# Cross-attention kernel: queries made further ahead, the values matmuls split over two 64-row halves, and PSUM pools regrouped

A Trainium2 kernel in Tile, reviewed for correctness before it was run.

## The reference

~~~python
import numpy as np
import jax
import jax.numpy as jnp
def _softmax(x, axis=-1):
    return jax.nn.softmax(x, axis=axis)
def _gelu(x):
    return jax.nn.gelu(x, approximate=True)
def _silu(x):
    return jax.nn.silu(x)
def _sigmoid(x):
    return jax.nn.sigmoid(x)
def _layernorm(x, axis=-1, eps=1e-05):
    m = jnp.mean(x, axis=axis, keepdims=True)
    v = jnp.var(x, axis=axis, keepdims=True)
    return (x - m) / jnp.sqrt(v + eps)
def _scatter_add(tgt, idx, src, axis=0):
    return tgt.at[idx].add(src)
def _segment_sum(src, seg, n):
    return jax.ops.segment_sum(src, seg, n)
kernel_name = 'mk_xattn_seq_d1_seqx_r4_d89dcf'
def setup_inputs(seed: int=0):
    np.random.seed(seed)
    _w = jnp.asarray
    def _rec_inputs():
        import jax
        import jax.numpy as jnp
        _rk = jax.random.key(seed)
        x = -0.000125 + 0.9999 * jax.random.normal(jax.random.fold_in(_rk, 1), (8, 256, 1024), jnp.float32)
        _lenS = 256 - jax.random.randint(jax.random.fold_in(_rk, 7), (8,), 0, max(1, 256 // 4) + 1, jnp.int32)
        _lenS2 = 256 - jax.random.randint(jax.random.fold_in(_rk, 8), (8,), 0, max(1, 256 // 4) + 1, jnp.int32)
        _ctx_4096P = jax.random.normal(jax.random.fold_in(_rk, 11), (8, 16, 1024), jnp.float32)
        _ctx_4096c = jax.random.dirichlet(jax.random.fold_in(_rk, 511), 0.3 * jnp.ones((16,), jnp.float32), (8, 256))
        _ctx_4096t = jnp.einsum('bsk,bkd->bsd', _ctx_4096c, _ctx_4096P)
        _ctx_4096t = _ctx_4096t * jax.lax.rsqrt(jnp.mean(jnp.square(_ctx_4096t)) + 1e-12) * 0.953939
        ctx_4096 = 0.000227908 + 0.99994 * (_ctx_4096t + 0.3 * jax.random.normal(jax.random.fold_in(_rk, 611), (8, 256, 1024), jnp.float32))
        _validS = jnp.arange(256)[None, :] < _lenS[:, None]
        _validS2 = jnp.arange(256)[None, :] < _lenS2[:, None]
        _causal = jnp.tril(jnp.ones((256, 256), dtype=bool))
        mask_BxS2_bf1 = jnp.ones((8, 256), dtype=bool)
        return (x, ctx_4096, mask_BxS2_bf1)
    x, ctx_4096, mask_BxS2_bf1 = _rec_inputs()
    def _L0_xattn_setup():
        import jax, jax.numpy as jnp
        import numpy as np
        HIDDEN = 1024
        HEADS = 32
        HEAD_DIM = HIDDEN // HEADS
        LN_EPS = 1e-05
        def _split_heads(x):
            B, S, _ = x.shape
            return x.reshape(B, S, HEADS, HEAD_DIM).transpose(0, 2, 1, 3)
        key = jax.random.key(seed)
        ks = jax.random.split(key, 7)
        B, S, SLOTS = (2, 1024, 128)
        hidden_states = jax.random.normal(ks[0], (B, S, HIDDEN), dtype=jnp.float32)
        memory_keys = jax.random.normal(ks[1], (B, SLOTS, HIDDEN), dtype=jnp.float32)
        memory_values = jax.random.normal(ks[2], (B, SLOTS, HIDDEN), dtype=jnp.float32)
        attention_mask = jnp.ones((B, SLOTS), dtype=jnp.bool_)
        Wq = jax.random.normal(ks[3], (HIDDEN, HIDDEN), dtype=jnp.float32) / np.sqrt(HIDDEN)
        Wout = jax.random.normal(ks[4], (HIDDEN, HIDDEN), dtype=jnp.float32) / np.sqrt(HIDDEN)
        ln_gamma = jnp.ones((HIDDEN,), dtype=jnp.float32)
        ln_beta = jnp.zeros((HIDDEN,), dtype=jnp.float32)
        return dict(hidden_states=hidden_states, memory_keys=memory_keys, memory_values=memory_values, attention_mask=attention_mask, Wq=Wq, Wout=Wout, ln_gamma=ln_gamma, ln_beta=ln_beta)
    _L0_xattn_all = _L0_xattn_setup()
    _L0_xattn_in = {k: v for k, v in _L0_xattn_all.items() if k in ('Wq', 'Wout', 'ln_gamma', 'ln_beta')}
    del _L0_xattn_all
    return {'x': x, 'ctx_4096': ctx_4096, 'mask_BxS2_bf1': mask_BxS2_bf1, 'L0_xattn_Wq': _L0_xattn_in['Wq'], 'L0_xattn_Wout': _L0_xattn_in['Wout'], 'L0_xattn_ln_gamma': _L0_xattn_in['ln_gamma'], 'L0_xattn_ln_beta': _L0_xattn_in['ln_beta']}
def reference(x, ctx_4096, mask_BxS2_bf1, L0_xattn_Wq, L0_xattn_Wout, L0_xattn_ln_gamma, L0_xattn_ln_beta):
    import jax
    import jax.numpy as jnp
    def _L0_xattn_ref(hidden_states, memory_keys, memory_values, attention_mask, Wq, Wout, ln_gamma, ln_beta):
        import jax, jax.numpy as jnp
        import numpy as np
        HIDDEN = 1024
        HEADS = 32
        HEAD_DIM = HIDDEN // HEADS
        LN_EPS = 1e-05
        def _split_heads(x):
            B, S, _ = x.shape
            return x.reshape(B, S, HEADS, HEAD_DIM).transpose(0, 2, 1, 3)
        residual = hidden_states
        mu = jnp.mean(hidden_states, axis=-1, keepdims=True)
        var = jnp.var(hidden_states, axis=-1, keepdims=True)
        x = (hidden_states - mu) * jax.lax.rsqrt(var + LN_EPS) * ln_gamma + ln_beta
        Q = _split_heads(x @ Wq.T)
        K = _split_heads(memory_keys)
        V = _split_heads(memory_values)
        scale = HEAD_DIM ** (-0.5)
        scores = jnp.einsum('bhsd,bhtd->bhst', Q, K) * scale
        mask = attention_mask[:, None, None, :]
        scores = jnp.where(mask, scores, -jnp.inf)
        probs = jax.nn.softmax(scores, axis=-1)
        attn = jnp.einsum('bhst,bhtd->bhsd', probs, V)
        B, _, S, _ = attn.shape
        attn = attn.transpose(0, 2, 1, 3).reshape(B, S, HIDDEN)
        out = attn @ Wout.T
        return residual + out
    x = _L0_xattn_ref(x, ctx_4096, ctx_4096, mask_BxS2_bf1, L0_xattn_Wq, L0_xattn_Wout, L0_xattn_ln_gamma, L0_xattn_ln_beta)
    return x
_drawn_inputs = setup_inputs
def setup_inputs(seed=0):
    import zlib
    import numpy as np
    out = dict(_drawn_inputs(seed))
    spreads = {'L0_xattn_ln_gamma': (1.0, 0.2), 'L0_xattn_ln_beta': (0.0, 0.362)}
    factors = {}
    for name, (base, spread) in spreads.items():
        noise = np.random.default_rng([zlib.crc32(name.encode()), seed]).standard_normal(out[name].shape)
        drawn = base * np.exp(spread * noise) if base else spread * noise
        out[name] = jnp.asarray(drawn.astype(out[name].dtype))
    for name, factor in factors.items():
        out[name] = (out[name] * factor).astype(out[name].dtype)
    return out
~~~

## The kernel before

This version passed the check below.

~~~python
import math
from contextlib import ExitStack
import concourse.bass as bass
import concourse.tile as tile
from concourse import mybir
from concourse.bass import ds, ts
from concourse.masks import make_identity
from concourse._compat import with_exitstack
F32 = mybir.dt.float32
U8 = mybir.dt.uint8
AF = mybir.ActivationFunctionType
ALU = mybir.AluOpType
P = 128
HEADS = 32
LN_EPS = 1e-5
MASKED = 3.0e38
NO_SCORE = 1.0e38
@with_exitstack
def xattn_kernel(
    ctx: ExitStack,
    tc: tile.TileContext,
    x: bass.AP,
    kT: bass.AP,
    v: bass.AP,
    mask: bass.AP,
    wqT: bass.AP,
    woT: bass.AP,
    gamma: bass.AP,
    beta: bass.AP,
    out: bass.AP,
):
    nc = tc.nc
    B, S, D = x.shape
    T = v.shape[1]
    HD = D // HEADS
    NC = D // P
    NQ = NC
    NH = P // HD
    NS = S // P
    NT = T // P
    NO = D // 512
    K = 32
    NA = P // K
    assert NH == 4 and NS == 2 and NT == 2 and S == 256 and T == 256 and NA == 4
    NEG_SCALE = -1.0 / math.sqrt(HD)
    N = B * NQ
    const = ctx.enter_context(tc.tile_pool(name="const", bufs=1))
    xp = ctx.enter_context(tc.tile_pool(name="xp", bufs=2))
    rp = ctx.enter_context(tc.tile_pool(name="rp", bufs=2))
    lnp = ctx.enter_context(tc.tile_pool(name="lnp", bufs=2))
    kvp = ctx.enter_context(tc.tile_pool(name="kvp", bufs=3))
    qp = ctx.enter_context(tc.tile_pool(name="qp", bufs=4))
    atp = ctx.enter_context(tc.tile_pool(name="atp", bufs=16))
    ep = ctx.enter_context(tc.tile_pool(name="ep", bufs=6))
    etp = ctx.enter_context(tc.tile_pool(name="etp", bufs=2))
    ptp = ctx.enter_context(tc.tile_pool(name="ptp", bufs=3))
    op = ctx.enter_context(tc.tile_pool(name="op", bufs=2))
    sm = ctx.enter_context(tc.tile_pool(name="sm", bufs=12))
    PS = bass.MemoryType.PSUM
    ps_s = ctx.enter_context(tc.tile_pool(name="ps_s", bufs=4, space=PS))
    ps_x = ctx.enter_context(tc.tile_pool(name="ps_x", bufs=1, space=PS))
    ps_q = ctx.enter_context(tc.tile_pool(name="ps_q", bufs=1, space=PS))
    ps_v = ctx.enter_context(tc.tile_pool(name="ps_v", bufs=1, space=PS))
    ps_o = ctx.enter_context(tc.tile_pool(name="ps_o", bufs=1, space=PS))
    ident = const.tile([P, P], F32, tag="ident", name="ident")
    make_identity(nc, ident)
    mhalf = const.tile([P, NS], F32, tag="mhalf", name="mhalf")
    nc.gpsimd.memset(mhalf, -0.5)
    ctx.enter_context(tc.manual_schedule())
    xs, ks, vs, rs = {}, {}, {}, {}
    def load_x(b):
        xs[b] = xp.tile([P, NS, D], F32, tag="x", name=f"x_{b}")
        nc.sync.dma_start(xs[b], x[b].rearrange("(c p) d -> p c d", p=P))
    def load_k(n):
        b, g = divmod(n, NQ)
        ks[n] = kvp.tile([P, 2, T], F32, tag="k", name=f"k_{n}")
        nc.sync.dma_start(ks[n], kT[b, ts(g // 2, 2 * P), :].rearrange("(c p) t -> p c t", p=P))
    def load_v(n):
        b, g = divmod(n, NQ)
        vs[n] = kvp.tile([P, NT, 2 * P], F32, tag="v", name=f"v_{n}")
        nc.sync.dma_start(
            vs[n], v[b, :, ts(g // 2, 2 * P)].rearrange("(c p) d -> p c d", p=P)
        )
    def load_res(b, s):
        rs[b, s] = rp.tile([P, D], F32, tag="r", name=f"r_{b}_{s}")
        nc.sync.dma_start(rs[b, s], x[b, ts(s, P), :])
    load_x(0)
    gam = const.tile([P, NC], F32, tag="gam", name="gam")
    bet = const.tile([P, NC], F32, tag="bet", name="bet")
    nc.sync.dma_start(gam, gamma)
    nc.sync.dma_start(bet, beta)
    wq = const.tile([P, NC, D], F32, tag="wq", name="wq")
    mk = const.tile([P, B, T], U8, tag="mk", name="mk")
    wo = const.tile([P, NC, D], F32, tag="wo", name="wo")
    for c in range(NC):
        nc.sync.dma_start(wq[:, c, :], wqT[ts(c, P), :])
    nc.sync.dma_start(mk, mask.to_broadcast([P, B, T]))
    load_k(0)
    load_x(1)
    load_v(0)
    xnTs, qs = {}, {}
    def layernorm(b):
        mv = sm.tile([P, NS, 2], F32, tag="mv", name=f"mv_{b}", bufs=2)
        for s in range(NS):
            st = sm.tile([P, 2, 6], F32, tag="st", name=f"st_{b}_{s}", bufs=4)
            for h in range(2):
                nc.vector.bn_stats(st[:, h, :], xs[b][:, s, ts(h, 512)])
            nc.vector.bn_aggr(mv[:, s, :], st.rearrange("p h k -> p (h k)"))
        ve = sm.tile([P, NS], F32, tag="ve", name=f"ve_{b}", bufs=2)
        nc.vector.tensor_scalar(ve, mv[:, :, 1], LN_EPS, None, ALU.add)
        rstd = sm.tile([P, NS], F32, tag="rstd", name=f"rstd_{b}", bufs=2)
        nc.gpsimd.tensor_tensor(rstd, ve, mhalf, ALU.pow)
        for s in range(NS):
            nc.vector.tensor_scalar(
                xs[b][:, s, :], xs[b][:, s, :], mv[:, s, 0:1], rstd[:, s : s + 1],
                ALU.subtract, ALU.mult,
            )
        xnTs[b] = lnp.tile([P, NC, S], F32, tag="xnT", name=f"xnT_{b}")
    def transpose_x(b, pair):
        pt = ps_x.tile([P, 2, S], F32, tag="px", name=f"px_{b}_{pair}")
        for i in range(2):
            for s in range(NS):
                nc.tensor.transpose(
                    pt[:, i, ts(s, P)], xs[b][:, s, ts(2 * pair + i, P)], ident
                )
        for i in range(2):
            c = 2 * pair + i
            nc.scalar.activation(
                xnTs[b][:, c, :], pt[:, i, :], AF.Identity,
                bias=bet[:, c : c + 1], scale=gam[:, c : c + 1],
            )
    pqs = {}
    def make_q(n):
        b, o = divmod(n, NQ)
        pqs[n] = ps_q.tile([P, S], F32, tag="pq", name=f"pq_{n}")
        for c in range(NC):
            nc.tensor.matmul(
                pqs[n], wq[:, c, ts(o, P)], xnTs[b][:, c, :],
                start=(c == 0), stop=(c == NC - 1),
            )
    def copy_q(n):
        qs[n] = qp.tile([P, S], F32, tag="q", name=f"q_{n}")
        nc.scalar.activation(qs[n], pqs.pop(n), AF.Copy, scale=NEG_SCALE)
    mbs, scs, pTs, pvs, ats, pos = {}, {}, {}, {}, {}, {}
    def mask_bias(b):
        mbs[b] = sm.tile([P, T], F32, tag="mb", name=f"mb_{b}", bufs=2)
        nc.vector.tensor_scalar(mbs[b], mk[:, b, :], 1.0, -MASKED, ALU.subtract, ALU.mult)
    def scores(n):
        scs[n] = [
            ps_s.tile([P, NS, T], F32, tag="sc", name=f"sc_{n}_{j}") for j in range(NH)
        ]
        for s in range(NS):
            for j in range(NH):
                r = slice(j * HD, (j + 1) * HD)
                nc.tensor.matmul(
                    scs[n][j][:, s, :], qs[n][r, ts(s, P)], ks[n - n % 2][r, n % 2, :],
                    start=True, stop=True,
                )
    def softmax(n):
        pss = scs.pop(n)
        eT = etp.tile([P, 2 * NA, NH, NS, K], F32, tag="eT", name=f"eT_{n}")
        es, dens, rdens = {}, {}, {}
        def exps(j):
            e = es[j] = ep.tile([P, NS, T], F32, tag="e", name=f"e_{n}_{j}")
            mn = sm.tile([P, NS], F32, tag="mn", name=f"mn_{n}_{j}")
            den = dens[j] = sm.tile([P, NS], F32, tag="den", name=f"den_{n}_{j}")
            for s in range(NS):
                nc.vector.tensor_tensor_reduce(
                    out=e[:, s, :], in0=pss[j][:, s, :], in1=mbs[n // NQ], scale=1.0,
                    scalar=NO_SCORE, op0=ALU.add, op1=ALU.min, accum_out=mn[:, s : s + 1],
                )
                nc.scalar.activation(
                    e[:, s, :], e[:, s, :], AF.Exp, bias=mn[:, s : s + 1], scale=-1.0,
                    accum_out=den[:, s : s + 1],
                )
        def normalize(j):
            rden = sm.tile([P, NS], F32, tag="rden", name=f"rden_{n}_{j}")
            nc.vector.reciprocal(rden, dens[j])
            for s in range(NS):
                nc.gpsimd.tensor_scalar(
                    es[j][:, s, :], es[j][:, s, :], rden[:, s : s + 1], 1.0,
                    ALU.mult, ALU.mult,
                )
        def blocks(j):
            nc.vector.transpose(
                eT[:, :, j, :, :], es[j].rearrange("p s (b t) -> p b s t", t=K)
            )
        exps(0)
        exps(1)
        normalize(0)
        exps(2)
        normalize(1)
        exps(3)
        normalize(2)
        blocks(0)
        normalize(3)
        blocks(1)
        blocks(2)
        blocks(3)
        pT = pTs[n] = ptp.tile([P, NT, NA, NH, NS, K], F32, tag="pT", name=f"pT_{n}")
        src = eT.rearrange("p (t q) j s k -> p q t (j s k)", t=NT)
        dst = pT.rearrange("p t a j s k -> p a t (j s k)")
        for i in range(NA):
            for a in range(NA):
                q = (a + i) % NA
                nc.sync.dma_start(dst[ts(q, K), a], src[ts(a, K), q])
    def values(n):
        pv = pvs[n] = ps_v.tile([P, NA, NS, K], F32, tag="pv", name=f"pv_{n}")
        pT = pTs.pop(n)
        for t in range(NT):
            for j in range(NH):
                nc.tensor.matmul(
                    pv[j * HD : (j + 1) * HD], vs[n - n % 2][:, t, ds(n % 2 * P + j * HD, HD)],
                    pT[:, t, :, j, :, :],
                    start=(t == 0), stop=(t == NT - 1),
                )
    def copy_at(n):
        at = ats[n] = atp.tile([P, NS, NA, K], F32, tag="at", name=f"at_{n}")
        nc.scalar.copy(at, pvs.pop(n).rearrange("p a s k -> p s a k"))
    def project(m):
        b, i = divmod(m, NQ)
        s, h = divmod(i // 2, NO)
        if i % 2 == 0:
            pos[m // 2] = ps_o.tile([P, 512], F32, tag="po", name=f"po_{b}_{s}_{h}")
        po = pos[m // 2]
        for c in range(4 * (i % 2), 4 * (i % 2) + 4):
            at = ats[b * NQ + c].rearrange("p s a k -> p s (a k)")
            nc.tensor.matmul(
                po, at[:, s, :], wo[:, c, ts(h, 512)],
                start=(c == 0), stop=(c == NC - 1),
            )
    os_ = {}
    def store(m):
        b, i = divmod(m, NQ)
        s, h = divmod(i // 2, NO)
        if h == 0:
            os_[b, s] = op.tile([P, D], F32, tag="o", name=f"o_{b}_{s}")
        o = os_[b, s]
        nc.vector.tensor_tensor(
            o[:, ts(h, 512)], pos.pop(m // 2), rs[b, s][:, ts(h, 512)], ALU.add
        )
        if h == NO - 1:
            nc.sync.dma_start(out[b, ts(s, P), :], o)
    layernorm(0)
    mask_bias(0)
    for pair in range(NC // 2):
        transpose_x(0, pair)
    make_q(0)
    copy_q(0)
    for c in range(NC):
        nc.sync.dma_start(wo[:, c, :], woT[ts(c, P), :])
    make_q(1)
    scores(0)
    copy_q(1)
    softmax(0)
    for n in range(N + 1):
        b, g = divmod(n, NQ)
        m = n - NQ
        if n % 2 == 0 and n + 2 < N:
            load_k(n + 2)
            load_v(n + 2)
        if m >= 0 and m % 4 == 0:
            load_res(m // NQ, m % NQ // 4)
        if g == 6 and b + 2 < B:
            load_x(b + 2)
        if n + 1 < N:
            scores(n + 1)
        if n > 1:
            copy_at(n - 2)
        if m >= 1 and m % 2 == 0:
            store(m - 1)
        if g in (4, 5) and b + 1 < B:
            transpose_x(b + 1, 2 * (g - 4))
        if n + 2 < N:
            make_q(n + 2)
        if g in (4, 5) and b + 1 < B:
            transpose_x(b + 1, 2 * (g - 4) + 1)
        if n + 1 < N:
            softmax(n + 1)
        if n + 2 < N:
            copy_q(n + 2)
        if g == 3 and b + 1 < B:
            layernorm(b + 1)
            mask_bias(b + 1)
        if m >= 0:
            project(m)
        if n > 0:
            values(n - 1)
    copy_at(N - 1)
    for m in range(N - NQ + 1, N):
        if m % 4 == 0:
            load_res(m // NQ, m % NQ // 4)
        project(m)
        if m % 2 == 1:
            store(m)
def kernel(x, ctx_4096, mask_BxS2_bf1, L0_xattn_Wq, L0_xattn_Wout, L0_xattn_ln_gamma, L0_xattn_ln_beta):
    import numpy as np
    import concourse.bacc as bacc
    from concourse.bass_utils import run_bass_kernel_spmd
    x = np.ascontiguousarray(x)
    v = np.ascontiguousarray(ctx_4096)
    arrays = {
        "x": x,
        "kT": np.ascontiguousarray(v.transpose(0, 2, 1)),
        "v": v,
        "mask": np.ascontiguousarray(mask_BxS2_bf1).view(np.uint8)[None],
        "wqT": np.ascontiguousarray(np.asarray(L0_xattn_Wq).T),
        "woT": np.ascontiguousarray(np.asarray(L0_xattn_Wout).T),
        "gamma": np.ascontiguousarray(np.asarray(L0_xattn_ln_gamma).reshape(-1, P).T),
        "beta": np.ascontiguousarray(np.asarray(L0_xattn_ln_beta).reshape(-1, P).T),
    }
    arrays = {f"in_{n}_dram": a for n, a in arrays.items()}
    nc = bacc.Bacc("TRN2", target_bir_lowering=False, num_devices=1)
    args = [
        nc.dram_tensor(n, a.shape, mybir.dt.from_np(a.dtype), kind="ExternalInput").ap()
        for n, a in arrays.items()
    ]
    args.append(nc.dram_tensor("out_0_dram", x.shape, F32, kind="ExternalOutput").ap())
    with tile.TileContext(nc) as tc:
        xattn_kernel(tc, *args)
    r = run_bass_kernel_spmd(nc, [arrays], core_ids=[0])
    return r.results[0]["out_0_dram"]
~~~

## The change

The change cuts the probability shuffle from sixteen DMAs per head group to eight by permuting the key order on the host. It then runs the values product as two 64-row matmul streams, one per half of the query blocks, each in its own PSUM bank. Query projections run up to about ten groups ahead, borrowing the output bank while no projection needs it, and layernorm and transposes move a batch earlier. The transpose tiles share the two value banks so that PSUM still fits in eight banks, and residual loads and stores shrink to 512 columns.

~~~diff
--- before.py
+++ after.py
@@ -40,28 +40,29 @@
     NT = T // P
     NO = D // 512
     K = 32
     NA = P // K
+    NI = T // (2 * K)
+    AHEAD = NQ + 2
     assert NH == 4 and NS == 2 and NT == 2 and S == 256 and T == 256 and NA == 4
     NEG_SCALE = -1.0 / math.sqrt(HD)
     N = B * NQ
     const = ctx.enter_context(tc.tile_pool(name="const", bufs=1))
     xp = ctx.enter_context(tc.tile_pool(name="xp", bufs=2))
     rp = ctx.enter_context(tc.tile_pool(name="rp", bufs=2))
     lnp = ctx.enter_context(tc.tile_pool(name="lnp", bufs=2))
     kvp = ctx.enter_context(tc.tile_pool(name="kvp", bufs=3))
-    qp = ctx.enter_context(tc.tile_pool(name="qp", bufs=4))
+    qp = ctx.enter_context(tc.tile_pool(name="qp", bufs=AHEAD))
     atp = ctx.enter_context(tc.tile_pool(name="atp", bufs=16))
     ep = ctx.enter_context(tc.tile_pool(name="ep", bufs=6))
     etp = ctx.enter_context(tc.tile_pool(name="etp", bufs=2))
-    ptp = ctx.enter_context(tc.tile_pool(name="ptp", bufs=3))
+    ptp = ctx.enter_context(tc.tile_pool(name="ptp", bufs=2))
     op = ctx.enter_context(tc.tile_pool(name="op", bufs=2))
     sm = ctx.enter_context(tc.tile_pool(name="sm", bufs=12))
     PS = bass.MemoryType.PSUM
     ps_s = ctx.enter_context(tc.tile_pool(name="ps_s", bufs=4, space=PS))
-    ps_x = ctx.enter_context(tc.tile_pool(name="ps_x", bufs=1, space=PS))
+    ps_v = ctx.enter_context(tc.tile_pool(name="ps_v", bufs=2, space=PS))
     ps_q = ctx.enter_context(tc.tile_pool(name="ps_q", bufs=1, space=PS))
-    ps_v = ctx.enter_context(tc.tile_pool(name="ps_v", bufs=1, space=PS))
     ps_o = ctx.enter_context(tc.tile_pool(name="ps_o", bufs=1, space=PS))
     ident = const.tile([P, P], F32, tag="ident", name="ident")
     make_identity(nc, ident)
     mhalf = const.tile([P, NS], F32, tag="mhalf", name="mhalf")
@@ -76,15 +77,17 @@
         ks[n] = kvp.tile([P, 2, T], F32, tag="k", name=f"k_{n}")
         nc.sync.dma_start(ks[n], kT[b, ts(g // 2, 2 * P), :].rearrange("(c p) t -> p c t", p=P))
     def load_v(n):
         b, g = divmod(n, NQ)
-        vs[n] = kvp.tile([P, NT, 2 * P], F32, tag="v", name=f"v_{n}")
-        nc.sync.dma_start(
-            vs[n], v[b, :, ts(g // 2, 2 * P)].rearrange("(c p) d -> p c d", p=P)
-        )
-    def load_res(b, s):
-        rs[b, s] = rp.tile([P, D], F32, tag="r", name=f"r_{b}_{s}")
-        nc.sync.dma_start(rs[b, s], x[b, ts(s, P), :])
+        vs[n] = kvp.tile([P, NI, 2 * P], F32, tag="v", name=f"v_{n}")
+        for r in range(2):
+            nc.sync.dma_start(
+                vs[n][ts(r, 2 * K)],
+                v[b, :, ts(g // 2, 2 * P)].rearrange("(i p) d -> p i d", p=2 * K),
+            )
+    def load_res(b, s, h):
+        rs[b, s, h] = rp.tile([P, 512], F32, tag="r", name=f"r_{b}_{s}_{h}")
+        nc.sync.dma_start(rs[b, s, h], x[b, ts(s, P), ts(h, 512)])
     load_x(0)
     gam = const.tile([P, NC], F32, tag="gam", name="gam")
     bet = const.tile([P, NC], F32, tag="bet", name="bet")
     nc.sync.dma_start(gam, gamma)
@@ -116,9 +119,9 @@
                 ALU.subtract, ALU.mult,
             )
         xnTs[b] = lnp.tile([P, NC, S], F32, tag="xnT", name=f"xnT_{b}")
     def transpose_x(b, pair):
-        pt = ps_x.tile([P, 2, S], F32, tag="px", name=f"px_{b}_{pair}")
+        pt = ps_v.tile([P, 2, S], F32, tag="pv", name=f"px_{b}_{pair}")
         for i in range(2):
             for s in range(NS):
                 nc.tensor.transpose(
                     pt[:, i, ts(s, P)], xs[b][:, s, ts(2 * pair + i, P)], ident
@@ -129,11 +132,15 @@
                 xnTs[b][:, c, :], pt[:, i, :], AF.Identity,
                 bias=bet[:, c : c + 1], scale=gam[:, c : c + 1],
             )
     pqs = {}
-    def make_q(n):
+    def make_q(n, second=False):
         b, o = divmod(n, NQ)
-        pqs[n] = ps_q.tile([P, S], F32, tag="pq", name=f"pq_{n}")
+        if second:
+            po = ps_o.tile([P, 512], F32, tag="po", name=f"pq_{n}")
+            pqs[n] = po[:, :S]
+        else:
+            pqs[n] = ps_q.tile([P, S], F32, tag="pq", name=f"pq_{n}")
         for c in range(NC):
             nc.tensor.matmul(
                 pqs[n], wq[:, c, ts(o, P)], xnTs[b][:, c, :],
                 start=(c == 0), stop=(c == NC - 1),
@@ -157,9 +164,9 @@
                     start=True, stop=True,
                 )
     def softmax(n):
         pss = scs.pop(n)
-        eT = etp.tile([P, 2 * NA, NH, NS, K], F32, tag="eT", name=f"eT_{n}")
+        eT = etp.tile([P, 2 * NI, NH, NS, K], F32, tag="eT", name=f"eT_{n}")
         es, dens, rdens = {}, {}, {}
         def exps(j):
             e = es[j] = ep.tile([P, NS, T], F32, tag="e", name=f"e_{n}_{j}")
             mn = sm.tile([P, NS], F32, tag="mn", name=f"mn_{n}_{j}")
@@ -185,8 +192,10 @@
             nc.vector.transpose(
                 eT[:, :, j, :, :], es[j].rearrange("p s (b t) -> p b s t", t=K)
             )
         exps(0)
+        if n > 1:
+            copy_at(n - 2)
         exps(1)
         normalize(0)
         exps(2)
         normalize(1)
@@ -196,28 +205,34 @@
         normalize(3)
         blocks(1)
         blocks(2)
         blocks(3)
-        pT = pTs[n] = ptp.tile([P, NT, NA, NH, NS, K], F32, tag="pT", name=f"pT_{n}")
-        src = eT.rearrange("p (t q) j s k -> p q t (j s k)", t=NT)
-        dst = pT.rearrange("p t a j s k -> p a t (j s k)")
-        for i in range(NA):
-            for a in range(NA):
-                q = (a + i) % NA
-                nc.sync.dma_start(dst[ts(q, K), a], src[ts(a, K), q])
+        move(n, eT)
+    def move(n, eT):
+        pT = pTs[n] = ptp.tile([P, 2, NI, NH, NS, K], F32, tag="pT", name=f"pT_{n}")
+        for a, p in ((0, 0), (2, 1), (1, 1), (3, 0), (0, 1), (2, 0), (1, 0), (3, 1)):
+            r, al = divmod(a, 2)
+            nc.sync.dma_start(
+                pT[ts(2 * r + p, K), al], eT[ts(a, K), ts(p, NI)],
+            )
     def values(n):
-        pv = pvs[n] = ps_v.tile([P, NA, NS, K], F32, tag="pv", name=f"pv_{n}")
+        pvs[n] = [
+            ps_v.tile([P, 2, NS, K], F32, tag="pv", name=f"pv_{n}_{r}") for r in range(2)
+        ]
         pT = pTs.pop(n)
-        for t in range(NT):
+        for i in range(NI):
             for j in range(NH):
-                nc.tensor.matmul(
-                    pv[j * HD : (j + 1) * HD], vs[n - n % 2][:, t, ds(n % 2 * P + j * HD, HD)],
-                    pT[:, t, :, j, :, :],
-                    start=(t == 0), stop=(t == NT - 1),
-                )
+                for r in range(2):
+                    nc.tensor.matmul(
+                        pvs[n][r][j * HD : (j + 1) * HD],
+                        vs[n - n % 2][ts(r, 2 * K), i, ds(n % 2 * P + j * HD, HD)],
+                        pT[ts(r, 2 * K), :, i, j, :, :],
+                        start=(i == 0), stop=(i == NI - 1),
+                    )
     def copy_at(n):
         at = ats[n] = atp.tile([P, NS, NA, K], F32, tag="at", name=f"at_{n}")
-        nc.scalar.copy(at, pvs.pop(n).rearrange("p a s k -> p s a k"))
+        for r, pv in enumerate(pvs.pop(n)):
+            nc.scalar.copy(at[:, :, ts(r, 2), :], pv.rearrange("p a s k -> p s a k"))
     def project(m):
         b, i = divmod(m, NQ)
         s, h = divmod(i // 2, NO)
         if i % 2 == 0:
@@ -228,69 +243,77 @@
             nc.tensor.matmul(
                 po, at[:, s, :], wo[:, c, ts(h, 512)],
                 start=(c == 0), stop=(c == NC - 1),
             )
-    os_ = {}
     def store(m):
         b, i = divmod(m, NQ)
         s, h = divmod(i // 2, NO)
-        if h == 0:
-            os_[b, s] = op.tile([P, D], F32, tag="o", name=f"o_{b}_{s}")
-        o = os_[b, s]
-        nc.vector.tensor_tensor(
-            o[:, ts(h, 512)], pos.pop(m // 2), rs[b, s][:, ts(h, 512)], ALU.add
-        )
-        if h == NO - 1:
-            nc.sync.dma_start(out[b, ts(s, P), :], o)
+        o = op.tile([P, 512], F32, tag="o", name=f"o_{b}_{s}_{h}")
+        nc.vector.tensor_tensor(o, pos.pop(m // 2), rs.pop((b, s, h)), ALU.add)
+        nc.sync.dma_start(out[b, ts(s, P), ts(h, 512)], o)
     layernorm(0)
     mask_bias(0)
     for pair in range(NC // 2):
         transpose_x(0, pair)
     make_q(0)
     copy_q(0)
     for c in range(NC):
         nc.sync.dma_start(wo[:, c, :], woT[ts(c, P), :])
+    load_x(2)
     make_q(1)
     scores(0)
     copy_q(1)
     softmax(0)
-    for n in range(N + 1):
+    made = 2
+    for n in range(N):
         b, g = divmod(n, NQ)
         m = n - NQ
+        new_q = [q for q in range(made, min(n + AHEAD, made + 1 + (b == 0)) + (b > 0)) if q < N]
         if n % 2 == 0 and n + 2 < N:
             load_k(n + 2)
             load_v(n + 2)
-        if m >= 0 and m % 4 == 0:
-            load_res(m // NQ, m % NQ // 4)
-        if g == 6 and b + 2 < B:
-            load_x(b + 2)
+        if m >= 0 and m % 2 == 0:
+            load_res(m // NQ, *divmod(m % NQ // 2, NO))
+        if g == 6 and b + 3 < B:
+            load_x(b + 3)
         if n + 1 < N:
             scores(n + 1)
-        if n > 1:
-            copy_at(n - 2)
+        if n > 0:
+            values(n - 1)
         if m >= 1 and m % 2 == 0:
             store(m - 1)
-        if g in (4, 5) and b + 1 < B:
-            transpose_x(b + 1, 2 * (g - 4))
-        if n + 2 < N:
-            make_q(n + 2)
-        if g in (4, 5) and b + 1 < B:
-            transpose_x(b + 1, 2 * (g - 4) + 1)
+        if n == 2:
+            for pair in range(NC // 2):
+                transpose_x(1, pair)
+        if g in (4, 5) and b + 2 < B:
+            transpose_x(b + 2, 2 * (g - 4))
+        if new_q:
+            make_q(new_q[0])
+        if g in (4, 5) and b + 2 < B:
+            transpose_x(b + 2, 2 * (g - 4) + 1)
         if n + 1 < N:
             softmax(n + 1)
-        if n + 2 < N:
-            copy_q(n + 2)
+        for q in new_q[:1]:
+            copy_q(q)
+        if n == 1:
+            layernorm(1)
+        if g == 3 and b + 2 < B:
+            layernorm(b + 2)
         if g == 3 and b + 1 < B:
-            layernorm(b + 1)
             mask_bias(b + 1)
         if m >= 0:
             project(m)
-        if n > 0:
-            values(n - 1)
+        for q in new_q[1:]:
+            make_q(q, second=True)
+            copy_q(q)
+        made += len(new_q)
+    copy_at(N - 2)
+    values(N - 1)
     copy_at(N - 1)
-    for m in range(N - NQ + 1, N):
-        if m % 4 == 0:
-            load_res(m // NQ, m % NQ // 4)
+    store(N - NQ - 1)
+    for m in range(N - NQ, N):
+        if m % 2 == 0:
+            load_res(m // NQ, *divmod(m % NQ // 2, NO))
         project(m)
         if m % 2 == 1:
             store(m)
 def kernel(x, ctx_4096, mask_BxS2_bf1, L0_xattn_Wq, L0_xattn_Wout, L0_xattn_ln_gamma, L0_xattn_ln_beta):
@@ -298,13 +321,15 @@
     import concourse.bacc as bacc
     from concourse.bass_utils import run_bass_kernel_spmd
     x = np.ascontiguousarray(x)
     v = np.ascontiguousarray(ctx_4096)
+    T = v.shape[1]
+    order = np.arange(T).reshape(T // 64, 2, 32).transpose(1, 0, 2).reshape(T)
     arrays = {
         "x": x,
-        "kT": np.ascontiguousarray(v.transpose(0, 2, 1)),
+        "kT": np.ascontiguousarray(v.transpose(0, 2, 1)[:, :, order]),
         "v": v,
-        "mask": np.ascontiguousarray(mask_BxS2_bf1).view(np.uint8)[None],
+        "mask": np.ascontiguousarray(np.asarray(mask_BxS2_bf1)[:, order]).view(np.uint8)[None],
         "wqT": np.ascontiguousarray(np.asarray(L0_xattn_Wq).T),
         "woT": np.ascontiguousarray(np.asarray(L0_xattn_Wout).T),
         "gamma": np.ascontiguousarray(np.asarray(L0_xattn_ln_gamma).reshape(-1, P).T),
         "beta": np.ascontiguousarray(np.asarray(L0_xattn_ln_beta).reshape(-1, P).T),
~~~

## The check

The check is the build for the chip, then a run in the instruction-level simulator with its race detector on. The run must end, and the outputs must be finite and agree with the reference within bounds. The ways it can end:

A. it passes
B. a data race: two accesses to the same memory (SBUF, PSUM or DRAM) that nothing orders, a PSUM bank conflict among them
C. a semaphore race: a wait that different increments can meet, or an increment or clear that is not ordered with a wait and can change what the wait sees
D. deadlock or hang: instructions wait on each other for ever, whether the build finds the cycle, the simulator stops, or the run times out
E. NaN or inf turns up in an output or on the way
F. wrong values: finite, but they differ from the reference by more than the check allows
G. a read of memory that was never written or still holds another tile's data, or an access out of bounds
H. the build refuses the kernel: no space, an operand or instruction that the hardware rules do not allow, or a check of the builder such as low-precision accumulation
I. the chip stops the program with an error

## The review, before the run

**Capacity.** PSUM is 4 (`ps_s`) + 2 (`ps_v`) + 1 (`ps_q`) + 1 (`ps_o`) = 8 banks, which fits exactly. SBUF is about 195 KiB plus a few KiB for `sm`, below the roughly 208 KiB usable.

**Key permutation.** `order` puts t = 64i + 32p + k at position (p, i, k). `blocks` writes block b = 4p + i. `move` puts query block a = 2r + al on partitions 64r + 32p + k. `load_v` puts t = 64i + (32p + k) on both 64-row halves. Contraction over 64 rows and four values of `i` covers all 256 keys. `copy_at` restores a = 2r + al. The mask uses the same `order`. Values are consistent.

**PSUM flags.** The two row halves write different tiles, hence different banks. The four `j` write different 32-partition quadrants, so `start=(i == 0)` clears nothing that belongs to another group.

**SBUF rotation, in program order.**
- `ptp` with 2: `values(n - 1)` now precedes `softmax(n + 1)`, so two tiles are live.
- `qp` with 10: at most q(n+2)..q(n+10) are live, which is nine.
- `xp`: x_2 takes x_0's slot after its transposes; x_{b+3} takes x_{b+1}'s slot, transposed earlier.
- `lnp`, `kvp`, `rp`, `op`, `atp` (at most 14 of 16) and `mb` all release before reuse.
- Residual keys and the tail, including `store(N - NQ - 1)`, match.

**The shared `pv` tag.** `values(n)` takes two tiles of tag `pv`, which is the whole pool (`bufs=2`). They are released only by `copy_at(n)`, issued inside `softmax(n + 2)` after `exps(0)`. `transpose_x` now takes `ps_v.tile([P, 2, S], F32, tag="pv", ...)` from the same pool.

At n = 2 the order is:
1. `scores(3)`, then `values(1)`: pv_1_0 and pv_1_1 hold both slots.
2. `transpose_x(1, pair)`: px_1_0 needs a slot for its first PE write.
3. `make_q(6)`.
4. `softmax(3)`: `exps(0)`, then `copy_at(1)`, which would free the slots.

The kernel runs under `tc.manual_schedule()`, and its hand interleaving assumes that each engine keeps written order. On ScalarE, the `AF.Identity` activations of px_1_0 come before `copy_at(1)`. They wait for the PE transposes. The transposes wait for a slot, and the slot waits for `copy_at(1)` behind those activations. That is a cycle. The old code had a private `ps_x` bank and no such edge.

The same shape returns at every `g in (4, 5)` with `b + 2 < B`, where `transpose_x(b + 2, ...)` also sits between `values(n - 1)` and `copy_at(n - 1)`. The prelude transposes are safe because no value tiles exist yet.

**The borrowed `po` bank.** `made` runs 2, 4, 6, 8, 10, 12, 14, 16, and n = 7 yields [16], so it is 17. At n = 8, `min(18, 18) + 1` gives `new_q` = [17, 18]. `project(0)` opens the only `po` tile, which stays live until `project(1)` at n = 9 and `store(1)` at n = 10. Then `make_q(18, second=True)` asks for the same slot on PE ahead of `project(1)`. With PE in order this is a second cycle. In batch 0 the borrowing is safe because no projection has begun.

**Least trust.** The n = 2 transposes inside the two-slot `pv` pool come first, and the n = 8 borrowed bank comes second. Only a scheduler free to hoist `copy_at(1)` over the px activations, and `project(1)` over `make_q(18)`, would escape both. The name `manual_schedule` speaks against that. No semaphore is written by hand, and Tile orders the memory accesses it traces, so races are unlikely.

Chances: A 11, B 2, C 1, D 78, E 1, F 2, G 2, H 3, I 0.

Forecast: D

## The result

The version deadlocked.

~~~text
DeadlockException: Deadlock detected!
Tile px_1_0_578 (needed by I-579, InstMatmult from kernel.py::126) is waiting for a slot of tag 'pv' of pool 'ps_v' (bufs=2); all of that tag's slots are held by pv_1_0_544, pv_1_1_545.
If the tiles on a line above must be live at the same time, raise bufs= for their tag or give some of them another tag.
  line 344, in kernel: with tile.TileContext(nc) as tc:
~~~

## The repair

A later version passed the same check. Against the failing version:

~~~diff
--- before.py
+++ after.py
@@ -193,7 +193,7 @@
                 eT[:, :, j, :, :], es[j].rearrange("p s (b t) -> p b s t", t=K)
             )
         exps(0)
-        if n > 1:
+        if n - 2 in pvs:
             copy_at(n - 2)
         exps(1)
         normalize(0)
@@ -267,7 +267,7 @@
     for n in range(N):
         b, g = divmod(n, NQ)
         m = n - NQ
-        new_q = [q for q in range(made, min(n + AHEAD, made + 1 + (b == 0)) + (b > 0)) if q < N]
+        new_q = range(made, min(made + (2 if b == 0 else 1), N))
         if n % 2 == 0 and n + 2 < N:
             load_k(n + 2)
             load_v(n + 2)
@@ -281,6 +281,8 @@
             values(n - 1)
         if m >= 1 and m % 2 == 0:
             store(m - 1)
+        if n == 2 or (g in (4, 5) and b + 2 < B):
+            copy_at(n - 1)
         if n == 2:
             for pair in range(NC // 2):
                 transpose_x(1, pair)
~~~

## Which parts matter

Each of these was run through the same check:

- only the part of the repair at lines 196 to 196 (from `if n > 1:`) of the failing version: deadlocked, as before
- only the part of the repair at lines 270 to 270 (from `new_q = [q for q in range(made, min(n + AHEAD, made + 1 + (b == 0)) + `) of the failing version: deadlocked, as before
- the repair without its part at lines 270 to 270 (from `new_q = [q for q in range(made, min(n + AHEAD, made + 1 + (b == 0)) + `) of the failing version: deadlocked ("DeadlockException: Deadlock detected! / Tile pq_18_1511 (needed by I-1512, InstMatmult from kernel.py::144) is waiting for a slot of tag 'po' of pool 'ps_o' (bufs=1); all of that tag's slots are held by po_0_0_0_1506. / If the tiles on a line above must be live at the same time, raise bufs= for their tag or give some of them another tag.")
- the repair without its part at lines 284 to 284 (from `if n == 2:`) of the failing version: deadlocked, as before

## Why

**The cause.** The change deletes the private transpose bank (`ps_x`, one bank) and puts the transposes into the values pool: `pt = ps_v.tile([P, 2, S], F32, tag="pv", name=f"px_{b}_{pair}")`. That pool has `bufs=2`, and `values(n)` now takes two tiles of the same tag, one per row half. One call of `values` therefore takes the whole tag, and no slot of it is freed until `copy_at` reads the tiles.

**Order at trip n = 2, as the code writes it:**
1. `values(n - 1)` is `values(1)`. Its matmuls write pv_1_0 and pv_1_1, so both slots are taken.
2. `if n == 2:` calls `transpose_x(1, 0)`. The PE transposes need a slot for px_1_0, and two `AF.Identity` activations on ScalarE read the result.
3. `softmax(3)` runs `exps(0)` and then `copy_at(1)`, the only reader of pv_1_0 and pv_1_1.

The waiter, px_1_0, stands before the instruction that frees its holders. The kernel runs under `tc.manual_schedule()`. If ScalarE keeps the written order, `copy_at(1)` stays behind the px_1_0 activations. Those wait for the transposes, and the transposes wait for the slot. The message names this waiter and these two holders. In the old version px had its own bank, so the edge did not exist.

**A second cycle behind it.** `new_q` yields pairs from q2 to q15 over trips 0 to 6. At n = 7 it yields only [16], because `min(17, 18)` is 17. At n = 8 it yields `range(17, 19)`, because `min(18, 18) + 1` is 19. In that trip `project(0)` opens po_0_0_0, and `make_q(18, second=True)` then asks for the only `po` slot. That slot is freed by `store(1)` at n = 10, which needs `project(1)` at n = 9, and both come later in the code.

**The repair, part by part.**
- The lines put in at 284 call `copy_at(n - 1)` before the transposes at n = 2 and at `g in (4, 5)`. They end the first cycle. Without them the kernel still deadlocks as before.
- Line 270 makes trip 7 produce [16, 17] and every trip of later batches at most one (none once q63 is made at n = 53). A second query is then never made while a projection holds `po`. Without it the build stops at pq_18 with po_0_0_0 as holder, so the second cycle is real. Alone it leaves the first deadlock in place.
- Line 196, `if n - 2 in pvs:`, is bookkeeping. Once `copy_at(n - 1)` has run early, the call in `softmax` would pop a missing key. Alone it deadlocks as before, since until then the condition is equal to `n > 1`. Leaving it out of the full repair was not run.

The repair cures both faults: it changes the order so that each holder is released before the next claimant. It adds no slot and disables no check.

The key permutation, the 64-row split of `values`, the eight-DMA `move`, the reduced `ptp`, the half-width residuals and stores and the earlier `load_x` remain in the passing version, as does the shared `pv` tag, so none of them fails once the order is mended. The split still belongs to the cause, since its two tiles per call take both slots.

**Not settled.** The message does not say what blocks `copy_at(1)`; ScalarE order is the reading of the code that fits. The `g in (4, 5)` half of the new condition was not run apart from the `n == 2` half, though the code there has the same order.

## On a chip

The build refuses the kernel, so nothing reaches a chip. Were this order emitted with its slot waits, it would hang there too: the Trainium skill's page "TensorE: Matmul & The Clock Gate" calls ScalarE's queue strict FIFO, so `copy_at(1)` could not pass the activations that wait on the transposes. That case was not run.

## The review in hindsight

The review was right in letter and cause. The deciding step was to treat the tag as a resource with two slots and to list trip n = 2 in code order: "pv_1_0 and pv_1_1 hold both slots", then px_1_0, then `copy_at(1)` inside `softmax(3)`. The tool names exactly these three tiles.

It also counted `made` by hand to `new_q` = [17, 18] at n = 8 and predicted that `make_q(18, second=True)` would wait on the open `po` tile. The run of the repair without line 270 confirmed this with pq_18 and po_0_0_0.

Its one open point was whether the scheduler might hoist `copy_at(1)` and `project(1)`. It answered that from the name `manual_schedule` and the hand interleaving of the code. There is no real flaw in the argument.

## What to carry to other kernels

When two kinds of tile are merged into one PSUM tag under `tc.manual_schedule()`, list one trip in code order and count the slots held at each first write; where no slot is left, the reader that frees a holder, and whatever that reader waits for, must come before the next claimant, and before whatever waits for that claimant, on every engine they share, unless `bufs=` is raised or one kind gets another tag. Do the same for a bank borrowed while it is idle: compute the loop's schedule expression trip by trip across the point where its real owner starts. The deadlock report here named one cycle, and the second was reported in a run with the first one cured, so look for others before calling one repair enough; here two separate reorderings were needed.
